# A change to a kernel

A Trainium2 kernel in Tile for eight cores. Each change is traced through the code before it is run; then its result is given, and at the end why.

## The inputs

From the reference program:

~~~python
kernel_name = 'mk_recurrent_d1_jaxref_r4_062429'
_drawn_inputs = setup_float32
def setup_float32(seed: int=0):
    np.random.seed(seed)
    _w = jnp.asarray
    def _L0_attn_setup():
        import jax, jax.numpy as jnp
        import numpy as np
        DIM = 256
        NUM_HEADS = 16
        DIM_HEAD = DIM // NUM_HEADS
        NORM = DIM_HEAD ** (-0.5)
        key = jax.random.key(0)
        k0, k1, k2, k3 = jax.random.split(key, 4)
        B, N = (2, 512)
        x = jax.random.normal(k0, (B, N, DIM), dtype=jnp.float32)
        Wq = jax.random.normal(k1, (NUM_HEADS, DIM_HEAD, DIM_HEAD), dtype=jnp.float32) * DIM_HEAD ** (-0.5)
        Wp = jax.random.normal(k2, (DIM, DIM), dtype=jnp.float32) * DIM ** (-0.5)
        bp = jax.random.normal(k3, (DIM,), dtype=jnp.float32) * 0.01
        return {'x': x, 'Wq': Wq, 'Wp': Wp, 'bp': bp}
    _L0_attn_in = _L0_attn_setup()
    def _L0_ffn_setup():
        import jax, jax.numpy as jnp
        import numpy as np
        import math
        BETA = 0.9
        THRESHOLD = 1.0
        NUM_STEPS = 5
        ALPHA = 2.0
        @jax.custom_vjp
        def spike_fn(u):
            return (u > 0).astype(u.dtype)
        def _spike_fwd(u):
            return (spike_fn(u), u)
        def _spike_bwd(u, g):
            s = jnp.pi / 2.0 * ALPHA * u
            return (g * (ALPHA / 2.0) / (1.0 + s * s),)
        spike_fn.defvjp(_spike_fwd, _spike_bwd)
        key = jax.random.key(0)
        k1, k2, k3 = jax.random.split(key, 3)
        n_embd = 256
        x = jax.random.normal(k1, (4, 512, n_embd), dtype=jnp.float32)
        W_fc = jax.random.normal(k2, (4 * n_embd, n_embd), dtype=jnp.float32) / math.sqrt(n_embd)
        W_proj = jax.random.normal(k3, (n_embd, 4 * n_embd), dtype=jnp.float32) / math.sqrt(4 * n_embd)
        return {'x': x, 'W_fc': W_fc, 'W_proj': W_proj}
    _L0_ffn_in = _L0_ffn_setup()
    _d = {'L0_attn_x': _L0_attn_in['x'], 'L0_attn_Wq': _L0_attn_in['Wq'], 'L0_attn_Wp': _L0_attn_in['Wp'], 'L0_attn_bp': _L0_attn_in['bp'], 'L0_ffn_W_fc': _L0_ffn_in['W_fc'], 'L0_ffn_W_proj': _L0_ffn_in['W_proj']}
    _x0 = _d['L0_attn_x']
    _d['L0_attn_x'] = jax.random.normal(jax.random.fold_in(jax.random.key(0), 1), (16, 1024, 256), dtype=_x0.dtype)
    del _x0
    return _d
def setup_float32(seed=0):
    import zlib
    import numpy as np
    out = dict(_drawn_inputs(seed))
    spreads = {}
    factors = {'L0_attn_bp': 8.0}
    for name, (base, spread) in spreads.items():
        noise = np.random.default_rng([zlib.crc32(name.encode()), seed]).standard_normal(out[name].shape)
        drawn = base * np.exp(spread * noise) if base else spread * noise
        out[name] = jnp.asarray(drawn.astype(out[name].dtype))
    for name, factor in factors.items():
        out[name] = (out[name] * factor).astype(out[name].dtype)
    return out
def setup_inputs():
    return {k: jnp.asarray(v).astype(jnp.bfloat16) for k, v in setup_float32(0).items()}
~~~

## The kernel

This version passes the check below.

~~~python
import concourse.bass as bass
from concourse import mybir
from concourse.masks import make_identity
A = mybir.ActivationFunctionType
O = mybir.AluOpType
BF = mybir.dt.bfloat16
F32 = mybir.dt.float32
I32 = mybir.dt.int32
CHUNKS = [(0, 0, 512), (0, 512, 512), (1, 0, 512), (1, 512, 256), (1, 768, 128), (1, 896, 128)]
def input_shard_spec():
    return {"L0_attn_x": (("core_a", "core_b", "hbm"), None, None)}
def kernel(tc, ins, outs):
    nc = tc.nc
    x, wq, wp, bp = ins["L0_attn_x"], ins["L0_attn_Wq"], ins["L0_attn_Wp"], ins["L0_attn_bp"]
    wfc, wpj = ins["L0_ffn_W_fc"], ins["L0_ffn_W_proj"]
    out = outs[0]
    PS = bass.MemoryType.PSUM
    with (
        nc.allow_low_precision(reason="bf16 operands of matmuls"),
        tc.tile_pool(name="one", bufs=1) as one,
        tc.tile_pool(name="work", bufs=2) as work,
        tc.tile_pool(name="ep", bufs=5) as ep,
        tc.tile_pool(name="ps_s", bufs=2, space=PS) as ps_s,
        tc.tile_pool(name="ps_o", bufs=1, space=PS) as ps_o,
        tc.tile_pool(name="ps_m", bufs=1, space=PS) as ps_m,
    ):
        xs = one.tile([128, 2, 8, 256], BF, name="xs")
        xv = [x[b, :, :].rearrange("(p j) d -> p j d", j=8) for b in range(2)]
        wq_s = one.tile([128, 2, 16], BF, name="wq_s")
        nc.sync.dma_start(out=xs[:, 0, 0:4, :], in_=xv[0][:, 0:4, :])
        nc.scalar.dma_start(out=xs[:, 0, 4:8, :], in_=xv[0][:, 4:8, :])
        nc.gpsimd.dma_start(out=wq_s[:], in_=wq[:, :, :].rearrange("(a h) e d -> (h e) a d", a=2))
        nc.sync.dma_start(out=xs[:, 1], in_=xv[1])
        wfc_s = one.tile([128, 8, 256], BF, name="wfc_s")
        nc.sync.dma_start(out=wfc_s[:], in_=wfc[:, :].rearrange("(c p) d -> p c d", p=128))
        wpj_s = one.tile([128, 2, 1024], BF, name="wpj_s")
        nc.sync.dma_start(out=wpj_s[:], in_=wpj[:, :].rearrange("(c p) f -> p c f", p=128))
        wp_s = one.tile([128, 2, 256], BF, name="wp_s")
        nc.sync.dma_start(out=wp_s[:], in_=wp[:, :].rearrange("(c p) d -> p c d", p=128))
        bp_s = one.tile([1, 256], BF, name="bp_s")
        nc.sync.dma_start(out=bp_s[:], in_=bp[:].unsqueeze(0))
        nc.scalar.preload_act_table(A.Exp)
        ident = one.tile([128, 128], BF, name="ident")
        make_identity(nc, ident[:])
        bmask = one.tile([128, 8, 16], BF, name="bmask")
        nc.gpsimd.memset(bmask[:], 1.0)
        nc.gpsimd.affine_select(out=bmask[:], in_=bmask[:], compare_op=O.is_ge, fill=0.0,
                                base=0, pattern=[[-16, 8], [0, 16]], channel_multiplier=1)
        nc.gpsimd.affine_select(out=bmask[:], in_=bmask[:], compare_op=O.is_ge, fill=0.0,
                                base=15, pattern=[[16, 8], [0, 16]], channel_multiplier=-1)
        wblk = one.tile([128, 4, 4, 32], BF, name="wblk")
        nc.gpsimd.memset(wblk[:], 0.0)
        sel = one.tile([128, 128], BF, name="sel")
        nc.gpsimd.memset(sel[:], 0.0)
        bias_k = one.tile([128, 1], F32, name="bias_k")
        for j in range(4):
            nc.gpsimd.memset(sel[32 * j:32 * j + 32, 32 * j + 16:32 * j + 17], -1.0)
            nc.gpsimd.memset(bias_k[32 * j:32 * j + 32, :], 1.0)
            nc.gpsimd.memset(bias_k[32 * j:32 * j + 16, :], 0.0)
        ones1 = one.tile([1, 128], BF, name="ones1")
        nc.gpsimd.memset(ones1[:], 1.0)
        va = one.tile([128, 2, 8, 16, 17], BF, name="va")
        nc.gpsimd.memset(va[:, :, :, :, 16:17], 1.0)
        def misc(shape, dt):
            return ps_m.tile(shape, dt, name="m", tag="m")
        wexp = one.tile([128, 2, 8, 16], BF, name="wexp")
        wv = one.tile([128, 2, 128], BF, name="wv")
        def build_wq():
            pw = misc([128, 2, 128], BF)
            for a in range(2):
                nc.gpsimd.tensor_tensor(out=wexp[:, a], in0=wq_s[:, a, :].unsqueeze(1).broadcast_to([128, 8, 16]), in1=bmask[:], op=O.mult)
                nc.tensor.transpose(pw[:, a, :], wexp[:, a].rearrange("p h d -> p (h d)"), ident[:])
            nc.scalar.copy(out=wv[:], in_=pw[:])
            for a in range(2):
                nc.gpsimd.tensor_copy(out=wblk[:, 2 * a:2 * a + 2, :, 0:16],
                                      in_=wv[:, a, :].rearrange("p (g h e) -> p g h e", g=2, h=4))
        xnt = one.tile([128, 2, 2, 1024], BF, name="xnt")
        def ln_stats(b, st):
            stats = work.tile([128, 8, 6], F32, name="stats")
            mv = work.tile([128, 8, 2], F32, name="mv")
            st["mv"] = mv
            for j in range(8):
                nc.vector.bn_stats(out=stats[:, j, :], in_=xs[:, b, j, :])
            for j in range(8):
                nc.vector.bn_aggr(out=mv[:, j, :], in_=stats[:, j, :])
        def ln_rstd(b, st):
            mv = st["mv"]
            v = work.tile([128, 8], F32, name="v")
            y = work.tile([128, 8], F32, name="rstd")
            nmr = work.tile([128, 8], F32, name="nmr")
            ii = work.tile([128, 8], I32, name="ii")
            tt = work.tile([128, 8], F32, name="tt")
            nc.vector.tensor_scalar(out=v[:], in0=mv[:, :, 1], scalar1=1e-5, scalar2=None, op0=O.add)
            nc.vector.tensor_scalar(out=ii[:], in0=v[:].bitcast(I32), scalar1=1, scalar2=None, op0=O.logical_shift_right)
            nc.vector.tensor_scalar(out=y[:].bitcast(I32), in0=ii[:], scalar1=-1.0, scalar2=float(0x5F3759DF), op0=O.mult, op1=O.add)
            for _ in range(3):
                nc.vector.tensor_tensor(out=tt[:], in0=y[:], in1=y[:], op=O.mult)
                nc.vector.tensor_tensor(out=tt[:], in0=tt[:], in1=v[:], op=O.mult)
                nc.vector.tensor_scalar(out=tt[:], in0=tt[:], scalar1=-0.5, scalar2=1.5, op0=O.mult, op1=O.add)
                nc.vector.tensor_tensor(out=y[:], in0=y[:], in1=tt[:], op=O.mult)
            nc.vector.scalar_tensor_tensor(out=nmr[:], in0=mv[:, :, 0], scalar=-1.0, in1=y[:], op0=O.mult, op1=O.mult)
            st["rstd"], st["nmr"] = y, nmr
            st["xn"] = work.tile([128, 8, 256], BF, name="xn")
        def ln_apply(b, st, js, eng):
            for j in js:
                if eng is nc.scalar:
                    nc.scalar.activation(st["xn"][:, j, :], xs[:, b, j, :], A.Identity, scale=st["rstd"][:, j:j + 1], bias=st["nmr"][:, j:j + 1])
                else:
                    eng.tensor_scalar(out=st["xn"][:, j, :], in0=xs[:, b, j, :], scalar1=st["mv"][:, j, 0:1], scalar2=st["rstd"][:, j:j + 1],
                                      op0=O.subtract, op1=O.mult)
        def ln_transpose(b, st, a, ps, eng):
            for j in range(8):
                nc.tensor.transpose(ps[:, j, :], st["xn"][:, j, 128 * a:128 * a + 128], ident[:])
            if eng is nc.scalar:
                nc.scalar.copy(out=xnt[:, b, a, :], in_=ps.rearrange("p j t -> p (j t)"))
            else:
                nc.vector.tensor_copy(out=xnt[:, b, a, :], in_=ps.rearrange("p j t -> p (j t)"))
        kt = one.tile([128, 2, 4, 1024], BF, name="kt")
        qt = one.tile([128, 2, 4, 1024], BF, name="qt")
        def proj_k(b, g, c, eng, ps=None):
            cs = slice(512 * c, 512 * c + 512)
            pk = ps if ps is not None else misc([128, 512], F32)[:]
            nc.tensor.matmul(pk, lhsT=wblk[:, g].rearrange("p h e -> p (h e)"), rhs=xnt[:, b, g // 2, cs], start=True, stop=True)
            if eng is nc.scalar:
                nc.scalar.activation(kt[:, b, g, cs], pk, A.Identity, bias=bias_k[:])
            else:
                nc.vector.tensor_scalar(out=kt[:, b, g, cs], in0=pk, scalar1=bias_k[:], scalar2=None, op0=O.add)
        def proj_q(b, g, c, eng, ps=None, sqe=None):
            cs = slice(512 * c, 512 * c + 512)
            sq = work.tile([128, 512], BF, name="sq")
            (sqe or nc.gpsimd).tensor_tensor(out=sq[:], in0=kt[:, b, g, cs], in1=kt[:, b, g, cs], op=O.mult)
            pq = ps if ps is not None else misc([128, 512], F32)[:]
            nc.tensor.matmul(pq, lhsT=wblk[:, g].rearrange("p h e -> p (h e)"), rhs=xnt[:, b, g // 2, cs], start=True, stop=False)
            nc.tensor.matmul(pq, lhsT=sel[:], rhs=sq[:], start=False, stop=True)
            if eng is nc.scalar:
                nc.scalar.copy(out=qt[:, b, g, cs], in_=pq)
            else:
                nc.vector.tensor_copy(out=qt[:, b, g, cs], in_=pq)
        def proj_v(b, jj):
            pv = misc([128, 2, 256], F32)
            for k in range(2):
                for a in range(2):
                    j = 2 * jj + k
                    nc.tensor.matmul(pv[:, k, 128 * a:128 * a + 128], lhsT=xnt[:, b, a, 128 * j:128 * j + 128], rhs=wv[:, a, :], start=True, stop=True)
            nc.vector.tensor_copy(out=va[:, b, 2 * jj:2 * jj + 2, :, 0:16], in_=pv[:].rearrange("p k (h e) -> p k h e", h=16))
        wfct = one.tile([128, 2, 1024], BF, name="wfct")
        wpjt = one.tile([128, 8, 256], BF, name="wpjt")
        wpt = one.tile([128, 2, 256], BF, name="wpt")
        def load_wfc(a):
            pt = misc([128, 8, 128], BF)
            for c in range(8):
                nc.tensor.transpose(pt[:, c, :], wfc_s[:, c, 128 * a:128 * a + 128], ident[:])
            nc.vector.tensor_copy(out=wfct[:, a, :], in_=pt[:].rearrange("p c f -> p (c f)"))
        def load_wpj(a):
            pt = misc([128, 8, 128], BF)
            for c in range(8):
                nc.tensor.transpose(pt[:, c, :], wpj_s[:, a, 128 * c:128 * c + 128], ident[:])
            nc.vector.tensor_copy(out=wpjt[:, :, 128 * a:128 * a + 128], in_=pt[:])
        def load_wp():
            pt = misc([128, 2, 2, 128], BF)
            for a in range(2):
                for c in range(2):
                    nc.tensor.transpose(pt[:, a, c, :], wp_s[:, c, 128 * a:128 * a + 128], ident[:])
            nc.vector.tensor_copy(out=wpt[:], in_=pt[:].rearrange("p a c d -> p a (c d)"))
        gate = one.tile([128, 16, 256], BF, name="gate")
        fst = {}
        def ffn_fc(b, c, f):
            if f == 0:
                fst["h"] = work.tile([128, 8, 512], BF, name="h")
            h = fst["h"]
            ph = misc([128, 512], F32)
            for a in range(2):
                nc.tensor.matmul(ph[:], lhsT=wfct[:, a, 128 * f:128 * f + 128], rhs=xnt[:, b, a, 512 * c:512 * c + 512], start=(a == 0), stop=(a == 1))
            r = work.tile([128, 512], F32, name="r")
            nc.vector.tensor_scalar(out=r[:], in0=ph[:], scalar1=0.0, scalar2=None, op0=O.max)
            nc.gpsimd.tensor_tensor(out=h[:, f, :], in0=r[:], in1=r[:], op=O.mult)
        def ffn_y(b, c, k):
            h = fst["h"]
            py = misc([128, 2, 256], F32)
            for i in range(2):
                for f in range(8):
                    nc.tensor.matmul(py[:, i, :], lhsT=h[:, f, 128 * (2 * k + i):128 * (2 * k + i) + 128], rhs=wpjt[:, f, :], start=(f == 0), stop=(f == 7))
            y = work.tile([128, 512], F32, name="y")
            nc.vector.tensor_copy(out=y[:], in_=py[:].rearrange("p a d -> p (a d)"))
            cnt = work.tile([128, 512], BF, name="cnt")
            nc.vector.tensor_scalar(out=cnt[:], in0=y[:], scalar1=1.0, scalar2=None, op0=O.is_gt)
            fst["y"], fst["mem"], fst["cnt"] = y, y, cnt
        def ffn_step():
            y, mem, cnt = fst["y"], fst["mem"], fst["cnt"]
            u = work.tile([128, 512], F32, name="u")
            nc.vector.scalar_tensor_tensor(out=u[:], in0=mem[:], scalar=0.9, in1=y[:], op0=O.mult, op1=O.add)
            nxt = work.tile([128, 512], F32, name="mem")
            nc.vector.scalar_tensor_tensor(out=nxt[:], in0=mem[:], scalar=1.0, in1=u[:], op0=O.is_gt, op1=O.subtract, reverse1=True)
            nc.vector.scalar_tensor_tensor(out=cnt[:], in0=nxt[:], scalar=1.0, in1=cnt[:], op0=O.is_gt, op1=O.add)
            fst["mem"] = nxt
        def ffn_gate(b, c, k):
            cnt = fst["cnt"]
            th = work.tile([128, 512], BF, name="th")
            nc.scalar.activation(th[:], cnt[:], A.Tanh, scale=0.1)
            t0 = b * 8 + 4 * c + 2 * k
            nc.vector.scalar_tensor_tensor(out=gate[:, t0:t0 + 2, :].rearrange("p a d -> p (a d)"), in0=th[:], scalar=1.0, in1=cnt[:], op0=O.add, op1=O.mult)
        state = {}
        def finish_group(ch, gs):
            b, t0, w = ch
            nt, ng = w // 128, len(gs)
            po = state.pop("po")
            rn = state["rn"]
            rc = work.tile([128, nt, 4 * ng], F32, name="rc")
            nc.vector.reciprocal(out=rc[:], in_=po[:, :, :, 16])
            nc.vector.tensor_tensor(out=rn[:, :, 64 * gs[0]:64 * gs[0] + 64 * ng].rearrange("p n (h e) -> p n h e", e=16), in0=po[:, :, :, 0:16],
                                    in1=rc[:].unsqueeze(3).broadcast_to([128, nt, 4 * ng, 16]), op=O.mult)
            if gs[-1] == 3:
                finish_chunk(ch)
        def finish_chunk(ch):
            b, t0, w = ch
            nt = w // 128
            last = ch == CHUNKS[-1]
            rn = state.pop("rn")
            j0 = t0 // 128
            mine = work.tile([128, nt, 256], BF, name="mine")
            kk = min(nt, 2)
            for k in range(0, nt, kk):
                pr = misc([128, 2, kk, 128], BF)
                for a in range(2):
                    for n in range(kk):
                        nc.tensor.transpose(pr[:, a, n, :], rn[:, k + n, 128 * a:128 * a + 128], ident[:])
                rt = work.tile([128, 2, kk * 128], BF, name="rt")
                nc.vector.tensor_copy(out=rt[:], in_=pr[:].rearrange("p a n t -> p a (n t)"))
                py = misc([128, kk, 256], F32)
                for n in range(kk):
                    for a in range(2):
                        nc.tensor.matmul(py[:, n, :], lhsT=rt[:, a, 128 * n:128 * n + 128], rhs=wpt[:, a, :], start=(a == 0), stop=False)
                    nc.tensor.matmul(py[:, n, :], lhsT=ones1[:], rhs=bp_s[:], start=False, stop=True)
                sg = work.tile([128, kk, 256], F32, name="sg")
                j = j0 + k
                nc.vector.scalar_tensor_tensor(out=sg[:], in0=py[:], scalar=0.1, in1=gate[:, b * 8 + j:b * 8 + j + kk, :], op0=O.mult, op1=O.mult)
                nc.vector.tensor_tensor(out=mine[:, k:k + kk, :], in0=sg[:], in1=xs[:, b, j:j + kk, :], op=O.add)
            every = work.tile([128, 8, nt * 256], BF, name="every")
            with tc.collective(replica_groups=[list(range(8))], shared_outs=[every[:]], sems=1) as cc:
                (recv,) = cc.sems
                inc = cc.remote_dma_broadcast_einops(every[:], mine[:].rearrange("p n d -> p (n d)"), remote_sem=recv, repeat="R p f -> S p R f")
                cc.wait_inc(recv, inc, acquire=[every[:]])
            ov = out[:, :, :].rearrange("(r b) (p j) d -> b p r j d", b=2, j=8)[b]
            for r in range(8):
                eng = nc.scalar if last and r % 2 else nc.sync
                eng.dma_start(out=ov[:, r, j0:j0 + nt, :], in_=every[:, r, :].rearrange("p (j d) -> p j d", d=256))
        units = []
        for ch in CHUNKS:
            nm = 512 // ch[2]
            units += [(ch, g, m, nm, h) for g in range(4) for m in range(0, 8, nm) for h in range(4)]
        tiles = [units[i:i + 3] for i in range(0, len(units), 3)]
        def scores(tl):
            st = ps_s.tile([128, 1536], F32, name="st", tag="s")
            for k in range(max(u[3] for u in tl)):
                for i, ((b, t0, w), g, m, nm, h) in enumerate(tl):
                    if k < nm:
                        o = 512 * i + w * k
                        nc.tensor.matmul(st[:, o:o + w], lhsT=kt[32 * h:32 * h + 32, b, g, 128 * (m + k):128 * (m + k) + 128],
                                         rhs=qt[32 * h:32 * h + 32, b, g, t0:t0 + w], start=True, stop=True)
            e = ep.tile([128, 1536], BF, name="e")
            n = 512 * len(tl)
            nc.scalar.activation(e[:, :n], st[:, :n], A.Exp, scale=4.0)
            return e
        def pv_matmuls(tl, e):
            for i, (ch, g, m, nm, h) in enumerate(tl):
                b, t0, w = ch
                nt = w // 128
                ng = 4 // nt
                gl = g % ng
                first = m == 0 and h == 0 and gl == 0
                if first:
                    state["po"] = ps_o.tile([128, nt, 4 * ng, 17], F32, name="po")
                    if g == 0:
                        state["rn"] = work.tile([128, nt, 256], BF, name="rn")
                po = state["po"]
                for k in range(nm):
                    for n in range(nt):
                        o = 512 * i + w * k + 128 * n
                        nc.tensor.matmul(po[:, n, 4 * gl + h, :], lhsT=e[:, o:o + 128], rhs=va[:, b, m + k, 4 * g + h, :],
                                         start=(first and k == 0 and n == 0), stop=(m + k == 7), skip_group_check=True)
                if m + nm == 8 and h == 3 and gl == ng - 1:
                    finish_group(ch, list(range(g - ng + 1, g + 1)))
        st0, st1 = {}, {}
        build_wq()
        ln_stats(0, st0)
        ln_rstd(0, st0)
        ln_apply(0, st0, [0, 3, 6], nc.vector)
        ln_apply(0, st0, [1, 4, 7], nc.scalar)
        ln_apply(0, st0, [2, 5], nc.gpsimd)
        pt0 = ps_s.tile([128, 8, 128], BF, name="pt0", tag="s")
        ln_transpose(0, st0, 0, pt0[:], nc.vector)
        ph0 = ps_s.tile([128, 3, 512], F32, name="ph0", tag="s")
        proj_k(0, 0, 0, nc.scalar, ps=ph0[:, 0, :])
        proj_k(0, 0, 1, nc.vector, ps=ph0[:, 1, :])
        proj_q(0, 0, 0, nc.vector, ps=ph0[:, 2, :], sqe=nc.vector)
        bg = []
        def put(t, f, *a):
            bg.append((t, f, a))
        put(0, lambda: ln_transpose(0, st0, 1, misc([128, 8, 128], BF)[:], nc.vector))
        for jj in range(4):
            put(0, proj_v, 0, jj)
        put(3, proj_q, 0, 0, 1, nc.vector)
        t = 4
        for g in range(1, 4):
            for c in range(2):
                put(t, proj_k, 0, g, c, nc.vector)
                t += 1
            for c in range(2):
                put(t, proj_q, 0, g, c, nc.vector)
                t += 1
        for f in (load_wfc, load_wpj):
            for a in range(2):
                put(t, f, a)
                t += 1
        put(t, load_wp)
        t += 1
        def put_ffn(t, b, c, dt):
            for f in range(8):
                put(t, ffn_fc, b, c, f)
                t += dt
            for k in range(2):
                put(t, ffn_y, b, c, k)
                for _ in range(4):
                    put(t, ffn_step)
                    t += 1
                put(t, ffn_gate, b, c, k)
            return t
        t = put_ffn(t, 0, 0, 1)
        t += 2
        put(t, ln_stats, 1, st1)
        put(t + 3, ln_rstd, 1, st1)
        put(t + 4, ln_apply, 1, st1, range(0, 4), nc.vector)
        put(t + 5, ln_apply, 1, st1, range(4, 8), nc.vector)
        for a in range(2):
            put(t + 6 + a, lambda a=a: ln_transpose(1, st1, a, misc([128, 8, 128], BF)[:], nc.vector))
        t += 8
        t = put_ffn(t, 0, 1, 1)
        for jj in range(4):
            put(t, proj_v, 1, jj)
            t += 1
        for g in range(4):
            for c in range(2):
                put(t, proj_k, 1, g, c, nc.vector)
                t += 1
            for c in range(2):
                put(t, proj_q, 1, g, c, nc.vector)
                t += 1
        t = put_ffn(t, 1, 0, 2)
        t = put_ffn(t, 1, 1, 2)
        prev = None
        k = 0
        for i, tl in enumerate(tiles):
            e = scores(tl)
            if prev is not None:
                pv_matmuls(*prev)
            while k < len(bg) and bg[k][0] <= i:
                bg[k][1](*bg[k][2])
                k += 1
            prev = (tl, e)
        assert k == len(bg), (k, len(bg), t)
        pv_matmuls(*prev)
~~~

## The check

Each version is built for the chip and then run in the instruction-level simulator with its race detector on. The run must end, and the outputs must be finite and agree with the reference within bounds. A version can fail by a data race, a semaphore race, a deadlock, NaN or inf, wrong values, a read of memory that it has not written, or a refusal by the build. The simulator fills memory that was never written with NaN and refuses most reads of bytes that still belong to an earlier tile. Tile gives a tile its slot at its first write; tiles of one tag take their slots in the order in which the code first writes them, while other ready work may be reordered; a deadlock over slots is found when the kernel is built.

## Change 1, to the kernel above

~~~diff
--- before.py
+++ after.py
@@ -19,7 +19,7 @@
         nc.allow_low_precision(reason="bf16 operands of matmuls"),
         tc.tile_pool(name="one", bufs=1) as one,
         tc.tile_pool(name="work", bufs=2) as work,
-        tc.tile_pool(name="ep", bufs=5) as ep,
+        tc.tile_pool(name="ep", bufs=6) as ep,
         tc.tile_pool(name="ps_s", bufs=2, space=PS) as ps_s,
         tc.tile_pool(name="ps_o", bufs=1, space=PS) as ps_o,
         tc.tile_pool(name="ps_m", bufs=1, space=PS) as ps_m,
@@ -347,15 +347,13 @@
                 t += 1
         t = put_ffn(t, 1, 0, 2)
         t = put_ffn(t, 1, 1, 2)
-        prev = None
+        es = [scores(tiles[0]), scores(tiles[1])]
         k = 0
         for i, tl in enumerate(tiles):
-            e = scores(tl)
-            if prev is not None:
-                pv_matmuls(*prev)
+            if i + 2 < len(tiles):
+                es.append(scores(tiles[i + 2]))
+            pv_matmuls(tl, es[i])
             while k < len(bg) and bg[k][0] <= i:
                 bg[k][1](*bg[k][2])
                 k += 1
-            prev = (tl, e)
         assert k == len(bg), (k, len(bg), t)
-        pv_matmuls(*prev)
~~~

### Trace

1. Hunks in the diff's order.
   - Hunk 1: pool `ep` goes from 5 to 6 slots. The tile `e` is [128, 1536] bf16, 3072 bytes per partition.
   - Hunk 2: `prev` goes away and `es` holds every `e`. Scores for tiles 0 and 1 are issued before the loop. Trip i issues scores(i+2), then `pv_matmuls(tl, es[i])`, then the background units with t <= i. The trailing `pv_matmuls(*prev)` is removed. Touched: tag "s" (2 slots of 3 banks), tag "e", and the order of `po`, `va`, `kt`, `qt`, `gate` and `wpt` against the background list.

2. Space. In pool `one`, the large tiles (`xs` 8192, `va` 8704, `xnt` 8192, `kt` and `qt` 16384 each, `gate` 8192) and the rest sum to about 88160 bytes. `work` is about 47072 bytes times 2, or 94144, with `every` at 16384 the largest. `ep` is now 18432. The total of 200736 lies below the about 208 KiB that the Trainium skill's SBUF page gives as usable. PSUM is unchanged at 6 + 1 + 1 banks.

3. Slots. Can lookahead 2 starve "e" or "s"? At trip i the live `e` tiles are i, i+1 and i+2, three of six slots. In "s" the order is pt0, ph0, s0, s1, s2. s2 takes s0's slot once the Exp of tile 0 has read it, and that Exp depends only on s0's matmuls. No PV stands in that chain, so no cycle appears.

4. Do early scores find their operands? Units of chunk 0 run g, m, h with nm = 1. Tile 0 is m=0 with h=0..2, tile 1 is (m0,h3), (m1,h0), (m1,h1), and tile 2 ends at m=2. They read `kt[.., 0, 0, 0:384]` and `qt[.., 0, 0, 0:512]`. The prologue calls `proj_k(0, 0, 0)`, `proj_k(0, 0, 1)` and `proj_q(0, 0, 0)`, so these bytes are written first.

5. Middle trips of the scores. Group 1 begins at unit 32, in tile 10, now issued at i=8. Its `proj_k` and `proj_q` sit at t=4 to 7, so they are done. Batch 1 begins at unit 256, in tile 85, issued at i=83. The list reaches t=21 after the weights, 37 after the first FFN, 47 after the second layer norm, 63 after the second FFN, 67 after `proj_v`, and its last `proj_q` of batch 1 is at t=82. That runs at the end of trip 82, just before scores(85).

6. Does PV find its operands? Formerly trip 0 issued scores(0), skipped PV, and ran the t=0 units. PV(0) came in trip 1. Now trip 0 issues scores(2), then `pv_matmuls(tiles[0], es[0])`, and only then the background. The t=0 units are `ln_transpose(0, st0, 1, ...)` and `put(0, proj_v, 0, jj)` for jj=0..3.
   - PV(0) reads `rhs=va[:, b, m + k, 4 * g + h, :]`, that is `va[:, 0, 0, 0..2, 0:17]`.
   - Earlier writes to `va` are only `nc.gpsimd.memset(va[:, :, :, :, 16:17], 1.0)`, which covers column 16.
   - Columns 0:16 are written only by `proj_v`'s `out=va[:, b, 2 * jj:2 * jj + 2, :, 0:16]`, with no call in the prologue.

7. Could reordering put `proj_v` ahead? Dependencies come from access in code order, so PV(0) reads and `proj_v` writes later. The later write is held behind the read. On every schedule the matmul takes 16 of 17 columns from unwritten SBUF. `va` is in a bufs=1 pool under its own tag and its slot exists through the memset, so no earlier tile's bytes are at issue: the contents are the NaN fill.

8. Consequence. The first matmul into `po` for h=0 has start=True and stores NaN in `po[:, 0, 0, 0:16]`; the other early matmuls, for the other n and for h=1 and h=2, have start=False and store NaN too. Later matmuls add to NaN. `finish_group` multiplies by `rc`, and `rn` goes through transpose and `wpt` to the output of chunk 0. Column 16 stays finite, which rescues nothing.

9. Remaining places. `gate` and `wpt` for chunk 0 are wanted at PV of tile 42 and written by t=37 and t=20. Batch 1 `va` is written by t=66 and read from tile 85. The last gate is at t=131 of 171 trips, so the assert holds. The last PV now happens inside trip 170.

10. Weighing. Space, slots and scores close. The read of `va` before `proj_v` is certain. It is a read of never-written memory by cause, and it should surface as NaN, because the simulator fills such bytes with NaN and the part-written tile gives the build no ground to refuse. The forecast is a failure met as NaN at the first PV matmuls.

Verdict before the run: it produces NaN or inf (chance of passing: 3 in 100).

### Result

The version read memory that it had not written, or went out of bounds.

~~~text
concourse.bass_interp.WorkerFailure: Worker process crashed during simulation: 1 (exit code 1), 2 (exit code 1), 3 (exit code 1), 4 (exit code 1), 5 (exit code 1), 6 (exit code 1), 7 (exit code 1), 8 (exit code 1)
Worker 1 raised RuntimeError: Attempt to read data for sbuf tensor va_155 (id: 18) accessed memory that's partially uninitialized
(The other workers' errors are in this exception's `raised`, and on stderr.)
~~~

## Trying a fix

Step 6 already found this fault. The message's `va_155` is the `va` tile, "partially uninitialized" because only column 16 is set when `pv_matmuls(tiles[0], es[0])` reads it, and all eight workers fail alike. The background units must come between the early scores and PV.

~~~diff
--- before.py
+++ after.py
@@ -353,7 +353,7 @@
             if i + 2 < len(tiles):
                 es.append(scores(tiles[i + 2]))
-            pv_matmuls(tl, es[i])
             while k < len(bg) and bg[k][0] <= i:
                 bg[k][1](*bg[k][2])
                 k += 1
+            pv_matmuls(tl, es[i])
         assert k == len(bg), (k, len(bg), t)
~~~

Background of trip i again precedes PV(i), exactly as in the passing kernel, so `va`, `gate` and `wpt` are written in time. Scores(i+2) still precede background i: tile 10 needs t up to 7 at trip 8, and tile 85 at trip 83 needs batch 1 projections, which end at t=82. Space and slot counts do not change. The small remaining risk is an unseen scheduling or slot conflict from lookahead 2. Chance of passing: 94 in 100.

The patched version passed the check.

The run confirms the moved order, with two score tiles ahead; it was not run on a chip. It cures the fault: `proj_v` writes `va` before PV(0). It gives up issuing PV(i) before the background of trip i. "The background units must come between" is too wide: the t=0 units could run once before the loop instead. "tile 10 needs t up to 7" is too strict: its unit of group 1 reads only what the units at t=4 and t=6 write, since chunk 0 does not read the `proj_q` with c=1 at t=7. "all eight workers fail alike" rests on exit codes; only Worker 1's error is printed.

## Why change 1 failed

Tile draws dependencies from code order, as step 7 uses it: a write that stands later is held behind the read and cannot supply it. In the passing kernel, `if prev is not None` skipped PV in trip 0, so the t=0 units stood first.

A chip would be harmed too (not run): the first PV would multiply by whatever those SBUF bytes held, so chunk 0 would be wrong.

The trace in hindsight. The trace's cause was right, its way of failing was not. Steps 6 and 7 decided it.

Step 10 is false: "a failure met as NaN at the first PV matmuls". The simulator refused the read itself, so the NaN spread of step 8 was never reached.

Step 2 is false: "`work` is about 47072 bytes times 2, or 94144", and "The total of 200736". The `work` tiles sum to 47584, which gives 95168 and a total of 201760, still below about 208 KiB.

The first result already settled that the build accepts the space and slots. The patched version ran to the end, so the later reads of step 9 and the early scores of steps 4 and 5 passed in it, with PV now after the background of its trip.

To carry over. When a software pipeline is changed so that a consumer runs earlier, check for each of its calls, the first one above all, which writers used to stand before it and whether every byte it reads, not just a memset column, is still written by then in code order.
